# A change to a kernel

A Trainium2 kernel in raw Bass. Each change is traced through the code before it is run; then its result is given, and at the end why.

## The inputs

From the reference program:

~~~python
kernel_name = 'mk_recurrent_d2_jaxref_r8_9f4800'
~~~

The reference program's inputs, by name, type and shape:

~~~text
L0_attn_in_features: float32 [4, 1024, 128]
L0_attn_W_q: float32 [128, 128]
L0_attn_W_k: float32 [128, 128]
L0_attn_W_v: float32 [128, 128]
L0_attn_W_o: float32 [128, 128]
L0_ffn_W1: float32 [512, 128]
L0_ffn_b1: float32 [512]
L0_ffn_W2: float32 [128, 512]
L0_ffn_b2: float32 [128]
L0_ffn_scale: float32 []
L1_attn_Wq: float32 [128, 128]
L1_attn_Wk: float32 [128, 128]
L1_attn_Wv: float32 [128, 128]
L1_attn_Wg: float32 [128, 128]
L1_ffn_router_w: float32 [8, 128]
L1_ffn_router_b: float32 [8]
L1_ffn_fc1_w: float32 [8, 512, 128]
L1_ffn_fc1_b: float32 [8, 512]
L1_ffn_fc2_w: float32 [8, 128, 512]
L1_ffn_fc2_b: float32 [8, 128]
L1_ffn_layer_scale: float32 [8, 128]
~~~

## The kernel

This version passes the check below. Parts that the changes do not touch are left out, as marked.

~~~python
from contextlib import ExitStack
import numpy as np
import concourse.bass as bass
from concourse import mybir
F32 = mybir.dt.float32
BF16 = mybir.dt.bfloat16
I32 = mybir.dt.int32
ALU = mybir.AluOpType
ACT = mybir.ActivationFunctionType
AX = mybir.AxisListType
P = 128
B, S, D = 4, 1024, 128
# ... lines 13 to 15 left out
HALF = 512
FF = 512
FC = FF // P
# ... lines 19 to 49 left out
class Space:
# ... lines 51 to 57 left out
    def sb(self, name, shape, dt=F32):
        return self.stack.enter_context(self.nc.sbuf_tensor(name, shape, dt))
    def psum(self, name):
        return self.stack.enter_context(self.nc.psum_tensor(name, [P, 8, HALF], F32))
    def sem(self, name):
        return self.stack.enter_context(self.nc.semaphore(name))
def slot_width(slot):
    c, jt = slot
    return HALF * (c + 1) - max(HALF * c, P * jt)
def max_width(t, c):
    return min(HALF, P * (t + 1) - HALF * c)
def packs(w):
# ... lines 70 to 76 stand in the diff
            score(i)
        for part in range(2):
            for _, _, causal in both:
                if causal:
                    causal(i, part)
class Groups:
    def __init__(self, m):
# ... lines 84 to 89 left out
        self.max_done, self.max_read = m.sem("max_doneB"), m.sem("max_readB")
# ... lines 91 to 93 left out
    def fill_maximum(self, nc, s, unit, bank, done):
        heads, t, c = unit
        w, (choose, hide, _) = max_width(t, c), self.masks
        rows = lambda hq: slice(ROWS * (hq % 2), ROWS * (hq % 2) + ROWS)
        def score(i):
            r, a, to = rows(heads[i]), heads[i] // 2, w * i
            ins = nc.tensor.matmul(bank[:, to:to + w], self.q[r, s, a, t * P:t * P + P],
                                   self.k[r, s, a, HALF * c:HALF * c + w], start=True, stop=(c < t // 4))
            if c < t // 4:
                ins.then_inc(done, 1)
        def causal(i, part):
            r, to = rows(heads[i]), w * (i + 1)
            ins = nc.tensor.matmul(bank[:, to - P + ROWS * part:to], choose[r, part, :], hide[r, part, ROWS * part:P],
                                   start=False, stop=(part == 1))
            if part == 1 and i == len(heads) - 1:
                ins.then_inc(done, 1)
        return len(heads), score, None if c < t // 4 else causal
    def read_maximum(self, nc, par, unit, bank):
        heads, t, c = unit
        w = max_width(t, c)
        table, col = (self.mx, t) if c == 0 else (self.mx2, t - 4)
        if len(heads) == 1:
            dst, src = table[:, par, heads[0] % 2, heads[0] // 2, col:col + 1], bank[:, 0:w]
        else:
            dst, src = table[:, par, heads[0] % 2, :, col], bank[:, 0:2 * w].rearrange("p (a w) -> p a w", w=w)
        return nc.vector.tensor_reduce(dst, src, AX.X, ALU.max)
# ... lines 120 to 122 left out
        for half in range(2):
# ... lines 124 to 127 left out
        for half in range(2):
# ... lines 129 to 133 left out
class SecondLayer:
    def __init__(self, m, kept_until):
# ... lines 136 to 143 left out
        self.headT, self.last_out = m.sb("headTC", [P, S]), m.sb("last_outC", [P, HALF])
        self.stat, self.mom, self.held = m.sb("statC", [P, NT, 6]), m.sb("momC", [P, NT, 2]), m.sb("heldC", [P, 1])
        self.var, self.rstd = m.sb("varC", [P, NT]), m.sb("rstdC", [P, NT])
        self.xnT = m.sb("xnTC", [P, 2, S])
        self.x1, self.xn = m.sb("x1C", [P, NT, D]), m.sb("xnC", [P, NT, D])
        names = ("const init den_loaded rden_ready rden_stored in_loaded heads_loaded gated head_ready s_done x1_half x1_ready stats "
                 "moments var_ready rstd_ready xn_ready turned xnT_ready").split()
# ... lines 151 to 162 left out
def store_heads(sp, A, x, c, held, stored):
    b, s = divmod(x, QUADS)
    for hq in range(4):
        sp.dma_start(A["o0"][b, 4 * s + hq, :, c * HALF:(c + 1) * HALF], held[VW * hq:VW * hq + 2 * DH, :]).then_inc(stored[c], 16)
# ... lines 167 to 214 left out
        self.causal, self.before, self.rank = m.sb("causalD", [P, P]), m.sb("beforeR", [P, P], BF16), m.sb("rankR", [P, NE])
# ... lines 216 to 219 left out
class ExpertBuffers:
    def __init__(self, m):
        self.ident = m.sb("identE", [P, P])
        self.x = m.sb("xE", [P, BUFS, SLOT_TILES, ROW])
        self.fc1, self.fc2 = m.sb("fc1E", [P, BUFS, FF]), m.sb("fc2E", [P, BUFS, FC, D])
        self.b1, self.b2, self.ls = m.sb("b1E", [P, BUFS, FC]), m.sb("b2E", [P, BUFS, D]), m.sb("lsE", [P, BUFS, D])
# ... lines 226 to 245 left out
def project_and_ffn(nc, A, groups, kept_until):
    LOW, HIGH = slice(0, P // 2), slice(P // 2, P)
    with Space(nc) as m:
        ps = m.psum("psA")
# ... lines 250 to 252 left out
        w1, w2 = m.sb("w1A", [P, FF]), m.sb("w2A", [P, FC, P])
        b1, b2 = m.sb("b1A", [P, FC]), m.sb("b2A", [P, D])
        scale = m.sb("scaleA", [P, 1])
        first = m.sb("firstA", [P, 8 * D])
        eps, power = m.sb("epsA", [P, NT]), m.sb("powA", [P, NT])
        warm = m.sb("warmA", [P, NT])
        x = m.sb("xA", [P, NT, D])
        stat, mom, held = m.sb("statA", [P, NT, 6]), m.sb("momA", [P, NT, 2]), m.sb("heldA", [P, 1])
        var, rstd, shift = m.sb("varA", [P, NT]), m.sb("rstdA", [P, NT]), m.sb("shiftA", [P, NT])
        xn, xnT = m.sb("xnA", [P, NT, D]), m.sb("xnTA", [P, 2, S])
# ... lines 263 to 269 stand in the diff
        vaug = m.sb("vaugA", [P, 2, NT, H, VC])
        u = m.sb("uA", [P, 2, NT, D])
        loaded, ready = m.sem("constA"), m.sem("initA")
        x_loaded, stats, moments = m.sem("x_loadedA"), m.sem("statsA"), m.sem("momentsA")
        var_ready, rstd_ready, shift_ready, xn_ready = (m.sem(n) for n in ("var_readyA", "rstd_readyA", "shift_readyA", "xn_readyA"))
        turned, xnT_ready = m.sem("turnedA"), m.sem("xnT_readyA")
        projected, v_done, v_kept = m.sem("projectedA"), m.sem("v_doneA"), m.sem("v_keptA")
        first_moved, odd_ready, w_ready = m.sem("first_movedA"), m.sem("odd_readyA"), m.sem("w_readyA")
        terms_ready, roped_ready = m.sem("terms_readyA"), m.sem("roped_readyA")
        hi_ready, rest_ready = m.sem("hi_readyA"), m.sem("rest_readyA")
        mid_ready, lo_ready = m.sem("mid_readyA"), m.sem("lo_readyA")
# ... lines 281 to 287 stand in the diff
        fours = [slice(4 * half, 4 * half + 4) for half in range(2)]
        with nc.Block() as block:
            @block.sync
            def _(sp):
                def load(b):
                    sp.dma_start(x[:, :, :], A["x"][b].rearrange("(t p) c -> p t c", p=P)).then_inc(x_loaded, 16)
                def store_parts(b, name, part):
# ... lines 295 to 339 left out
            def _(dve):
# ... lines 341 to 349 left out
                def rope(b, half):
                    dve.wait_ge(roped_ready, 2 * b + half + 1)
                    dve.wait_ge(projected, 2 * b + half + 1)
                    for j in range(2):
                        V.tensor_tensor(terms[:, half, 2 * j, :], ps[:, 4 + j, :], cos[:, halves[half]], ALU.mult)
                        for source, target in ((LOW, HIGH), (HIGH, LOW)):
                            ins = V.tensor_tensor(terms[target, half, 2 * j + 1, :], ps[source, 4 + j, :], sin[source, halves[half]],
                                                  ALU.mult)
                    ins.then_inc(terms_ready, 1)
                def weights(b):
# ... lines 360 to 374 stand in the diff
                    if half == 0 and b >= 2:
                        dve.wait_ge(stored[b % 2], 16 * STORES * (b // 2))
# ... lines 377 to 382 stand in the diff
                    V.memset(aug[:, i, :], float(i)).then_inc(ready, 1)
                statistics(0)
                groups.clear(V, groups.q)
                groups.clear(V, groups.k)
                dve.wait_ge(loaded, 16 * (len(consts) + 2))
                for b in range(B):
                    if b:
                        add_bias(b - 1, 0)
# ... lines 391 to 409 stand in the diff
                pool.sem_inc(roped_ready, 2)
                def deviation(b):
                    pool.wait_ge(moments, NT * (b + 1))
                    nc.gpsimd.tensor_scalar(shift[:, :], mom[:, :, 0], -1.0, None, ALU.mult).then_inc(shift_ready, 1)
                    nc.gpsimd.tensor_tensor(var[:, :], mom[:, :, 1], eps[:, :], ALU.add).then_inc(var_ready, 1)
                    pool.wait_ge(var_ready, b + 1)
                    nc.gpsimd.tensor_tensor(rstd[:, :], var[:, :], power[:, :], ALU.pow).then_inc(rstd_ready, 1)
# ... lines 417 to 419 left out
                def rope(b, half):
                    pool.wait_ge(terms_ready, 2 * b + half + 1)
                    for j in range(2):
                        ins = nc.gpsimd.tensor_tensor(roped[:, j, halves[half]], terms[:, half, 2 * j, :],
                                                      terms[:, half, 2 * j + 1, :], ALU.add)
                    ins.then_inc(roped_ready, 1)
                def remainder(b, half):
                    pool.wait_ge(hi_ready, 2 * b + half + 1)
                    for j in range(2):
                        ins = nc.gpsimd.tensor_tensor(rest[:, j, halves[half]], roped[:, j, halves[half]],
                                                      hi[:, b % 2, j, halves[half]], ALU.subtract)
                    ins.then_inc(rest_ready, 1)
                def last_part(b, half):
                    pool.wait_ge(mid_ready, 2 * b + half + 1)
                    for j in range(2):
                        ins = nc.gpsimd.tensor_tensor(lo[:, b % 2, j, halves[half]], rest[:, j, halves[half]],
                                                      mid[:, b % 2, j, halves[half]], ALU.subtract)
# ... lines 437 to 450 left out
            def _(act):
# ... lines 452 to 464 left out
                def columns(b):
                    for half in range(2):
                        act.wait_ge(turned, 2 * b + half + 1)
                        nc.scalar.copy(xnT[:, b % 2, halves[half]], ps[:, 4 + half, :]).then_inc(xnT_ready, 1)
# ... lines 469 to 475 left out
                def first_part(b, half):
                    act.wait_ge(roped_ready, 2 * b + half + 3)
                    nc.scalar.copy(hi[:, b % 2, :, halves[half]], roped[:, :, halves[half]]).then_inc(hi_ready, 1)
                def second_part(b, half):
                    act.wait_ge(rest_ready, 2 * b + half + 1)
                    nc.scalar.copy(mid[:, b % 2, :, halves[half]], rest[:, :, halves[half]]).then_inc(mid_ready, 1)
                def gelu(b, half):
                    for c in range(FC):
                        act.wait_ge(h_done, 2 * FC * b + FC * half + c + 1)
                        if half == 1 and c == 0:
                            act.wait_ge(u_done, 2 * b + 1)
# ... lines 487 to 512 left out
            @block.tensor
            def _(pe):
                def turn_rows(b):
                    for t in range(NT):
                        pe.wait_ge(xn_ready, NT * b + t + 1)
                        ins = nc.tensor.transpose(ps[:, 4 + t // 4, (t % 4) * P:(t % 4) * P + P], xn[:, t, :], ident[:, :])
                        if t % 4 == 3:
# ... lines 520 to 525 stand in the diff
                    for t in range(NT):
                        ins = nc.tensor.matmul(ps[:, 6 + t // 4, (t % 4) * P:(t % 4) * P + P], xnT[:, b % 2, t * P:t * P + P],
                                               w_proj[:, 2, :], start=True, stop=True)
                        if t % 4 == 3:
                            ins.then_inc(v_done, 1)
                def two_maxima(n):
# ... lines 532 to 567 stand in the diff
                    pe.wait_ge(w_ready, b + 1)
                    feed_forward(b, 0)
# ... lines 570 to 576 stand in the diff
                        pe.wait_ge(terms_ready, 2 * b + 3)
                        project(b + 1, 1)
                        pe.wait_ge(u_ready, 2 * b + 2)
                        values(b + 1)
def attention(nc, A, groups, second, kept_until):
    NQ = B * QUADS
    slots = [(0, 0), (0, 1), (0, 3), (0, 2), (1, 0), (1, 2), (1, 4), (1, 5), (1, 3), (1, 7), (1, 6), (1, 1)]
    units = MAX_UNITS
    steps = [(j, heads) for j, slot in enumerate(slots) for heads in packs(slot_width(slot))]
    assert [max_width(t, c) for _, t, c in units[16:] + units[:16]] == [slot_width(slots[j]) for j, _ in steps]
    UNITS, SLOTS_B = len(units), len(slots)
# ... lines 588 to 593 left out
        first = [(x + 2, g) for g in range(AHEAD)]
        after = [(x + 1, g) for g in range(AHEAD, UNITS)] + first[:DELAY] + [(x + 1, None)] + first[DELAY:]
# ... lines 596 to 599 left out
    assert order[:EARLY] == [(0, g) for g in range(EARLY)]
# ... lines 601 to 610 left out
    with Space(nc) as m:
        ps = m.psum("psB")
# ... lines 613 to 622 left out
        out = [m.sb("outB", [P, HALF]), second.last_out]
        v = m.sb("vB", [P, QUADS, NT * 4 * VC + VW - VC])
        probs = m.sb("probsB", [P, DEEP, HALF])
# ... lines 626 to 628 left out
        max_done, max_read, combined, split = groups.max_done, groups.max_read, m.sem("combinedB"), m.sem("splitB")
# ... lines 630 to 632 left out
        halves = [slice(HALF * i, HALF * i + HALF) for i in range(2)]
        fours = [slice(4 * i, 4 * i + 4) for i in range(2)]
        half = [slice(ROWS * i, ROWS * i + ROWS) for i in range(2)]
        with nc.Block() as block:
            @block.sync
            def _(sp):
                def load_values(x):
                    b, s = divmod(x, QUADS)
                    sp.dma_start(v[:, s, 0:NT * 4 * VC].rearrange("p (t f) -> p t f", t=NT), A["v0"][b].rearrange(
                        "p (t f) -> p t f", t=NT)[:, :, s * 4 * VC:(s + 1) * 4 * VC]).then_inc(in_loaded[s], 16)
# ... lines 643 to 661 left out
                for x in range(GROUPS_AHEAD + 1):
                    load_values(x)
                sp.wait_ge(max_read, place_of[0, None] + 1)
                place(0)
                for x in range(GROUPS_AHEAD + 1, QUADS):
                    groups.load_first(sp, A, 0, x)
                    load_values(x)
                for x in range(NQ):
# ... lines 670 to 676 left out
                    if x + 1 < NQ:
                        sp.wait_ge(max_read, place_of[x + 1, None] + 1)
# ... lines 679 to 699 left out
                    if x + QUADS < NQ:
                        sp.wait_ge(pv_done, SLOTS_B * (x + 1))
                        groups.load_first(sp, A, *divmod(x + QUADS, QUADS))
                        load_values(x + QUADS)
            @block.vector
            def _(dve):
# ... lines 706 to 708 left out
                for n, (x, g) in list(enumerate(order))[EARLY:]:
                    if n == EARLY + AHEAD:
# ... lines 711 to 716 left out
                    dve.wait_ge(max_done, n + 1)
                    if g is None:
                        if x >= 2:
                            dve.wait_ge(neg_placed[par], PLACED * (x // 2))
                        nc.vector.tensor_copy(neg[:, par, :], mxb[n % RING][0:64, 0:P]).then_inc(max_read, 1)
                        continue
                    groups.read_maximum(nc, par, units[g], mxb[n % RING]).then_inc(max_read, 1)
                    if g == UNITS - 1:
                        dve.wait_ge(max_read, n + 1)
# ... lines 726 to 729 left out
                for half_of in halves:
# ... lines 731 to 740 left out
                for part, t4 in enumerate(fours):
                    dve.wait_ge(g2["x1_half"], part + 1)
                    nc.vector.tensor_tensor(x1[:, t4, :], x1[:, t4, :], second.x[:, t4, :], ALU.add).then_inc(g2["x1_ready"], 1)
# ... lines 744 to 756 left out
            def _(pool):
# ... lines 758 to 785 left out
                nc.gpsimd.tensor_tensor(second.var[:, :], second.mom[:, :, 1], second.eps[:, :], ALU.add).then_inc(g2["var_ready"], 1)
# ... lines 787 to 789 left out
            def _(act):
# ... lines 791 to 799 left out
                for x in range(NQ):
                    for e, (j, heads) in enumerate(steps):
# ... lines 802 to 812 left out
                        if x == NQ - 1 and e == TURN_AT + 2:
                            for part, half_of in enumerate(halves):
                                act.wait_ge(g2["turned"], part + 1)
                                nc.scalar.copy(second.xnT[:, 0, half_of], ps[:, part, :]).then_inc(g2["xnT_ready"], 1)
                keep(NQ - 1, 1)
            @block.tensor
            def _(pe):
                def turn_over(x):
                    n = place_of[x, None]
                    pe.wait_ge(max_read, n - RING + 1)
                    pe.wait_ge(split, 4 * (x + 1))
                    pe.wait_ge(loaded, 16 + 1)
                    nc.tensor.transpose(mxb[n % RING][0:64, 0:P], parts[:, x % 2, :, :].rearrange("p a r -> p (a r)"),
                                        ident[:, :]).then_inc(max_done, 1)
                def for_maximum(x, g):
                    n = place_of[x, g]
                    s = x % QUADS
                    if n >= RING:
                        pe.wait_ge(max_read, n - RING + 1)
                    if g == 0 and x >= GROUPS_AHEAD:
                        pe.wait_ge(in_loaded[s], LOADS * (x // QUADS + 1))
                    return groups.fill_maximum(nc, s, units[g], mxb[n % RING], max_done)
                def for_products(x, e):
# ... lines 836 to 838 left out
                    i0 = max(HALF * c, P * jt)
# ... lines 840 to 843 left out
                    elif n >= WIDER:
                        pe.wait_ge(max_read, len(order))
# ... lines 846 to 861 left out
                def products(x, j):
# ... lines 863 to 870 left out
                    for hq in range(4):
                        at, heads = next((e, heads) for e, (jj, heads) in enumerate(steps) if jj == j and hq in heads)
                        to = offset(heads, hq, w)
                        ins = nc.tensor.matmul(pv[VW * hq:VW * hq + VW, HALF - w:HALF], v[:, s, VC * (4 * jt + hq):VC * (4 * jt + hq) + VW],
# ... lines 875 to 880 left out
                def output_projection():
                    pe.wait_ge(g2["const"], 16 * 7)
                    pe.wait_ge(max_read, len(order))
# ... lines 884 to 897 left out
                for x, g in prologue[EARLY:]:
                    if g is None:
                        turn_over(x)
                    else:
                        side_by_side(for_maximum(x, g))
                waiting = []
                for x in range(NQ):
                    todo = stream(x)
                    pe.wait_ge(neg_placed[x % 2], PLACED * (x // 2 + 1))
                    for e, (j, heads) in enumerate(steps):
# ... lines 908 to 912 left out
                        side_by_side(*both)
# ... lines 914 to 924 left out
def between_layers(nc, A, groups, L, second, order, kept_until, last_parts):
    with Space(nc) as m:
        ps = m.psum("psC")
# ... lines 928 to 931 left out
        stat, mom, held, var, rstd, xn, xnT = (second.stat, second.mom, second.held, second.var, second.rstd, second.xn, second.xnT)
# ... lines 933 to 936 left out
        terms = m.sb("termsC", [P, 2, 4, HALF])
# ... lines 938 to 947 left out
        halves = [slice(half * HALF, half * HALF + HALF) for half in range(2)]
# ... lines 949 to 951 left out
        with nc.Block() as block:
            @block.sync
            def _(sp):
# ... lines 955 to 964 left out
                def pair(it, last):
                    x1_out = [[as_held(A[n][bass.ds(it * 2 + i + 1, 1)]) for n in ("x1", "xn1")]
                              for i in range(1 if last else 2)]
                    here = [bass.ds(it * 2 + i, 1) for i in range(2)]
                    vd, gd = [as_held(A["v1"][at]) for at in here], [as_held(A["g1"][at]) for at in here]
# ... lines 970 to 979 left out
                    if last:
# ... lines 981 to 988 left out
                    for i in range(2):
# ... lines 990 to 992 left out
                        if not last:
# ... lines 994 to 996 left out
                        if not last or i == 0:
# ... lines 998 to 1006 left out
                        if not last or i == 0:
# ... lines 1008 to 1017 left out
            def _(dve):
# ... lines 1019 to 1023 left out
                def heads(at):
                    dve.wait_ge(g["heads_loaded"], at(LOADS, LOADS))
                    for half, c in enumerate(halves):
                        nc.vector.tensor_tensor(headT[:, c], oT[:, c], scale[:, c], ALU.mult).then_inc(g["head_ready"], 1)
                def residual(at):
# ... lines 1029 to 1035 left out
                    for half, t4 in enumerate(fours):
                        dve.wait_ge(g["x1_half"], at(2, half + 1))
                        nc.vector.tensor_tensor(x1[:, t4, :], x1[:, t4, :], x[:, t4, :], ALU.add).then_inc(g["x1_ready"], 1)
# ... lines 1039 to 1047 left out
                    nc.vector.tensor_scalar(var[:, :], mom[:, :, 1], LN_EPS, None, ALU.add).then_inc(g["var_ready"], 1)
                    nc.vector.tensor_scalar(shift[:, :], mom[:, :, 0], -1.0, None, ALU.mult).then_inc(g["shift_ready"], 1)
                def pair(it, last):
                    for i in range(2):
                        at, ahead = turn(it, i), turn(it, i + 1)
                        def rope(half):
                            dve.wait_ge(g["roped_ready"], at(2, half + 1))
                            dve.wait_ge(g["projected"], at(2, half + 1))
                            for j in range(4):
                                ins = nc.vector.tensor_tensor(terms[:, half, j, :], ps[:, 2 + j, :], tables[:, j, halves[half]],
# ... lines 1058 to 1070 left out
                        nc.vector.tensor_tensor(L[:, NT * b:NT * b + NT, :], ps[:, 0, 0:NT * NE].rearrange("p (t e) -> p t e", e=NE),
                                                b_router[:, None, :].broadcast_to((P, NT, NE)),
                                                ALU.add).then_inc(g["logits_ready"], 1)
# ... lines 1074 to 1083 left out
            def _(pool):
# ... lines 1085 to 1093 left out
                def pair(it, last):
                    for i in range(2):
                        at = turn(it, i)
                        def rope(half):
# ... lines 1098 to 1100 left out
                            for j, ready in ((1, "k_roped"), (0, "roped_ready")):
                                nc.gpsimd.tensor_tensor(roped[:, j, halves[half]], terms[:, half, 2 * j, :],
                                                        terms[:, half, 2 * j + 1, :], ALU.add).then_inc(g[ready], 1)
                        rope(0)
                        if not last or i == 0:
                            deviation(turn(it, i + 1))
                        rope(1)
                        for half, c in enumerate(halves):
# ... lines 1109 to 1112 left out
                        for half, c in enumerate(halves if not last or i == 0 else ()):
# ... lines 1114 to 1121 left out
            def _(act):
# ... lines 1123 to 1125 left out
                def columns(at, i, half):
                    act.wait_ge(g["turned"], at(2, half + 1))
                    nc.scalar.copy(xnT[:, i, halves[half]], ps[:, half, :]).then_inc(g["xnT_ready"], 1)
                def pair(it, last):
                    for i in range(2):
                        at, ahead = turn(it, i), turn(it, i + 1)
                        def first_part(half):
                            act.wait_ge(g["roped_ready"], at(2, half + 3))
                            nc.scalar.copy(hi[i][:, :, halves[half]], roped[:, :, halves[half]]).then_inc(g["hi_ready"], 1)
                        def second_part(half):
                            act.wait_ge(g["rest_ready"], at(2, half + 1))
                            nc.scalar.copy(mid[i][:, :, halves[half]], rest[:, :, halves[half]]).then_inc(g["mid_ready"], 1)
                        if not last or i == 0:
# ... lines 1139 to 1151 left out
                        if not last or i == 0:
# ... lines 1153 to 1160 left out
                        for half in range(2 if not last or i == 0 else 0):
# ... lines 1162 to 1165 left out
                        for half in range(2):
                            act.wait_ge(g["inter_done"], at(2, half + 1))
                            nc.scalar.copy(inter[:, i, halves[half]], ps[:, 4 + half, :]).then_inc(g["inter_kept"], 1)
# ... lines 1169 to 1172 left out
            def _(pe):
# ... lines 1174 to 1188 left out
                def project(b, half):
                    for j in range(4):
                        if b and half == 0 and j >= 2:
                            pe.wait_ge(g["inter_kept"], 2 * b + j - 2)
                        ins = nc.tensor.matmul(ps[:, 2 + j, :], w_proj[:, j, :], xnT[:, b % 2, halves[half]], start=True, stop=True)
                    ins.then_inc(g["projected"], 1)
# ... lines 1195 to 1203 left out
                def by_token(b, j):
                    for t in range(NT):
                        if j == 1 and t % 4 == 0:
                            pe.wait_ge(g["v_kept"], 2 * b + t // 4 + 1)
                        ins = nc.tensor.matmul(place(6, t), xnT[:, b % 2, t * P:t * P + P], w_vg[:, j, :], start=True, stop=True)
                        if t % 4 == 3:
                            ins.then_inc(g["vg_done"], 1)
                pe.wait_ge(g["xnT_ready"], 2)
                project(0, 0)
                for b in range(B):
                    it, i = divmod(b, 2)
                    ahead = turn(it, i + 1)
                    pe.wait_ge(g["xnT_ready"], 2 * b + 2)
# ... lines 1217 to 1221 left out
                    project(b, 1)
# ... lines 1223 to 1225 left out
                    for t in range(NT):
                        ins = nc.tensor.matmul(ps[:, 0, t * NE:t * NE + NE], xnT[:, i, t * P:t * P + P], w_router[:, :],
# ... lines 1228 to 1253 left out
                    if b + 1 < B:
                        pe.wait_ge(g["xnT_ready"], 2 * b + 4)
                        project(b + 1, 0)
def routing(nc, A, m, counts, L, order):
    TK = 2 * NTILES
    before, rank, loaded = order.before, order.rank, order.loaded
# ... lines 1260 to 1266 left out
    first = m.sb("firstR", [P, 2, NTILES])
    chosen = m.sb("chosenR", [P, 2, NTILES, NE])
    both, winv = m.sb("bothR", [P, NTILES]), m.sb("winvR", [P, NTILES])
# ... lines 1270 to 1287 left out
    def count_tokens(pe, banks, filled):
# ... lines 1289 to 1291 left out
        nc.tensor.matmul(banks[:, 0:HALF], before[:, :], rhs, start=True, stop=True)
        nc.tensor.matmul(banks[:, HALF:2 * HALF], ones_b[:, :], rhs, start=True, stop=True).then_inc(filled, 1)
    def choose(dve, counts_read, counts_at):
        V = nc.vector
# ... lines 1296 to 1316 left out
        link(V.tensor_reduce(total[:, :], e[:, :, :], AX.X, ALU.add))
# ... lines 1318 to 1325 left out
        for kk in range(2):
# ... lines 1327 to 1341 left out
            if kk == 0:
                ready()
                link(V.scalar_tensor_tensor(p[1][:, :, :], chosen[:, 0], -2.0, p[0][:, :, :], ALU.mult, ALU.add))
                yield
        ready()
        link(V.tensor_tensor(both[:, :], best[:, 0, :], best[:, 1, :], ALU.add))
        yield
        ready()
        link(V.tensor_scalar(both[:, :], both[:, :], TOP_EPS, None, ALU.add))
# ... lines 1351 to 1370 left out
        for x in range(NE):
            ins = V.tensor_tensor_scan(upto[:, :, x], ones[:, :], tile_n[:, :, x], 0.0, ALU.mult, ALU.add)
# ... lines 1373 to 1379 left out
        link(V.tensor_tensor(pos[:, :, :], pos[:, :, :], inside, ALU.add))
# ... lines 1381 to 1385 left out
        link(V.tensor_reduce(own[:, :], pos[:, :, :], AX.X, ALU.add))
# ... lines 1387 to 1392 left out
        link(V.scalar_tensor_tensor(slot[:, :], flat2[1], -float(SLOTS), own[:, :], ALU.mult, ALU.add))
        yield
        ready()
        link(V.tensor_scalar(slot[:, :], slot[:, :], float(NE * SLOTS - NO_SLOT), None, ALU.add))
# ... lines 1397 to 1401 left out
        V.tensor_scalar(flat2[4], slot[:, :], float(NO_SLOT), None, ALU.add).then_inc(routed, 1)
# ... lines 1403 to 1408 left out
class LastBanks:
    def __init__(self, m):
        self.out, self.sums = m.sb("outD", [P, BANKS_KEPT, HALF]), m.sb("sumsD", [P, QUADS, 4 * (NT - 1)])
    def store_inside(self, sp, A, g, stored):
        b, s, first = g // QUADS, g % QUADS, 4 * (g % 2)
# ... lines 1414 to 1426 left out
def retention(nc, A, groups, L, order, expert, kept_until, last_parts, last_banks):
# ... lines 1428 to 1440 left out
        half = (i + 1) % 2
# ... lines 1442 to 1445 left out
    with Space(nc) as m:
        ps = m.psum("psD")
# ... lines 1448 to 1455 left out
        counts = m.sb("countsD", [P, 2, HALF])
# ... lines 1457 to 1460 left out
        cleared, v_loaded = m.sem("clearedD"), [m.sem(f"v_loadedD{i}") for i in range(2)]
# ... lines 1462 to 1470 left out
            return 4 * (group // 2) - (1 if group % 2 == 0 else 0)
        def scores_before(beat):
            return beat + (1 if beat > COUNT_AT else 0)
        def masked_at(tile):
            return PIECES * (tile // NT) + (2, 6, 11, 15)[tile % NT // 2] + 1
        with nc.Block() as block:
            @block.sync
# ... lines 1478 to 1484 stand in the diff
                kept_until.wait_second(sp)
                load_values(1)
                sp.dma_start(token[:, :, :], A["token"].rearrange("b p k -> p b k")).then_inc(x_loaded, 16)
                for b in range(B):
                    if b == 2:
                        sp.wait_ge(last_parts.ready, 1)
# ... lines 1491 to 1494 left out
                for n in range(BANKS):
# ... lines 1496 to 1515 left out
                    if n % (4 * QUADS) == 0 and n and n // (4 * QUADS) + 1 < B:
                        sp.wait_ge(po_done, 2 * n)
                        load_values(n // (4 * QUADS) + 1)
            @block.vector
            def _(dve):
                V = nc.vector
                route = choose(dve, score_read, COUNT_AT + 1)
                def add_magnitudes(n, s, units):
                    src, at = piece_bank[n % PIECE_RING], 0
                    for hq, t in units:
                        unit = 4 * (t - 1) + hq
                        ins = V.tensor_reduce(sums[:, s, unit:unit + 1], src[:, at:at + P * t], AX.X, ALU.add,
# ... lines 1528 to 1564 left out
            def _(pool):
# ... lines 1566 to 1576 left out
                    b, kk, t = i // (2 * NT), i // NT % 2, i % NT
                    pool.indirect_dma_start(A["slot_x"], bass.IndirectOffsetOnAxis(ap=index[:, kk, NT * b + t:NT * b + t + 1], axis=0),
                                            x[b][:, kk, t, :], None, bounds_check=ALL_SLOTS - 1, oob_is_err=False).then_inc(scattered, 16)
                label_rows()
                for i in range(2 * NT * B):
                    pool.wait_ge(piece_read, PIECES * FIRST_SCATTER + PIECES // SCATTERS * i + 1)
                    scatter(i)
# ... lines 1584 to 1589 stand in the diff
                    nc.scalar.activation(src, src, ACT.Abs, accum_out=sums[:, s, unit:unit + 1]).then_inc(score_read, 1)
                def keep_counts(n):
                    act.wait_ge(score_filled, n + 1)
                    nc.scalar.copy(counts[:, :, :].rearrange("p b f -> p (b f)"), score[n % SCORE_RING]).then_inc(score_read, 1)
                def magnitude(tile):
                    act.wait_ge(piece_read, masked_at(tile))
                    if tile == 0:
# ... lines 1597 to 1628 left out
            def _(pe):
# ... lines 1630 to 1634 left out
                def wide_part(n, s, hq, t, part):
                    r, cols = rows_of(hq % 2), slice(HALF * part, min(HALF * part + HALF, P * t))
# ... lines 1637 to 1660 left out
                def inside(tile):
# ... lines 1662 to 1664 left out
                    if tile % (NT * QUADS) == 0:
                        pe.wait_ge(v_loaded[b % 2], 16 * (b // 2 + 1))
# ... lines 1667 to 1720 left out
def experts_and_finish(nc, A, groups, expert, kept_until, last_parts, last_banks):
# ... lines 1722 to 1724 left out
    GELUS = 2 * FC
    with Space(nc) as m:
        ps = m.psum("psE")
# ... lines 1728 to 1733 left out
        xT, hT = m.sb("xTE", [P, 2, SLOTS]), m.sb("hTE", [P, FC, SLOTS])
# ... lines 1735 to 1759 left out
        with nc.Block() as block:
# ... lines 1761 to 1810 left out
            def _(pe):
# ... lines 1812 to 1831 left out
                for e in range(NE):
# ... lines 1833 to 1850 left out
                    for t in range(SLOT_TILES):
                        at = last_at[t] if e == NE - 1 else ps[:, 6 + t // 4, (t % 4) * P:(t % 4) * P + P]
                        for c in range(FC):
                            ins = nc.tensor.matmul(at, hT[:, c, t * P:t * P + P], fc2[:, i, c, :], start=(c == 0), stop=(c == FC - 1))
# ... lines 1855 to 1893 left out
            def _(dve):
                V = nc.vector
                V.memset(warm[:, :], 0.0).then_inc(den_step, 1)
                def add_retention(b):
# ... lines 1898 to 1900 left out
                    V.tensor_tensor(outT[:, :], inter[:, b % 2, :], intra[:, b % 2, :], ALU.add).then_inc(summed, 1)
                def denominators(b):
# ... lines 1903 to 1910 left out
                    V.tensor_tensor(later, later, sums[:, b % 2].rearrange("p q u h -> p u q h"), ALU.add).then_inc(den_step, 1)
# ... lines 1912 to 1924 left out
                def mean_squares(b):
# ... lines 1926 to 1929 left out
                    V.tensor_reduce(ms[:, :], sq[:, :, :].rearrange("p t (h d) -> p (t h) d", d=DH), AX.X,
                                    ALU.add).then_inc(ret_step, 1)
                    dve.wait_ge(ret_step, first + 2)
                    V.tensor_scalar(ms[:, :], ms[:, :], 1.0 / DH, RMS_EPS, ALU.mult, ALU.add).then_inc(ret_step, 1)
                def gate_retention(b):
# ... lines 1935 to 1942 left out
                    V.tensor_scalar(square[:, :], square[:, :], -0.5, 1.5, ALU.mult, ALU.add).then_inc(ret_step, 1)
# ... lines 1944 to 1952 left out
                def add_bias(e, part):
# ... lines 1954 to 1959 left out
                    V.tensor_tensor(y[:, t4, :], ps[:, 6 + part, 0:n * D].rearrange("p (t c) -> p t c", c=D),
                                    b2[:, e % BUFS, None, :].broadcast_to((P, n, D)), ALU.add).then_inc(y_biased, 1)
                def weigh(e, part):
# ... lines 1963 to 1975 left out
                    for t in range(t4.start, t4.stop):
                        V.scalar_tensor_tensor(z[:, e % 2, t, :], scaled[:, t, :], x[:, e % BUFS, t, D:D + 1], shared[:, e % 2, t, :],
                                               ALU.mult, ALU.add).then_inc(z_ready, 1)
                def last_expert():
# ... lines 1980 to 1987 left out
                    for t in range(SLOT_TILES):
                        dve.wait_ge(y_done, first + t + 1)
                        V.tensor_tensor(y[:, t, :], last_at[t], b2[:, i, :], ALU.add).then_inc(y_biased, 1)
# ... lines 1991 to 1993 left out
                        V.scalar_tensor_tensor(z[:, at, t, :], scaled[:, t, :], x[:, i, t, D:D + 1], shared[:, at, t, :],
                                               ALU.mult, ALU.add).then_inc(z_ready, 1)
# ... lines 1996 to 2012 left out
                def join(b):
                    dve.wait_ge(rows_in[b], rows_before[b] + 32)
                    V.tensor_tensor(rows[0][:, b], rows[0][:, b], rows[1][:, b], ALU.add).then_inc(moe_ready, 1)
                def result(b):
# ... lines 2017 to 2020 left out
                    for half, t4 in enumerate(fours):
                        dve.wait_ge(prod_ready, 2 * b + half + 1)
                        V.tensor_tensor(res[:, b, t4, :], rows[1][:, b, t4, :], x1[:, b, t4, :], ALU.add).then_inc(done, 1)
# ... lines 2024 to 2031 left out
        groups, order, logits, kept_until = Groups(m), TokenOrder(m), m.sb("logits", [P, NTILES, NE]), KeptUntil(m)
# ... lines 2033 to 2075 left out
def layouts(inp):
# ... lines 2077 to 2079 left out
    chunks = lambda w: np.ascontiguousarray(w.T.reshape(FC, P, -1).transpose(1, 0, 2))
    x = t["L0_attn_in_features"]
    wq, wk, wv = (t["L0_attn_W_" + n].T for n in "qkv")
    q1, k1, v1, g1 = (t["L1_attn_W" + n] for n in "qkvg")
    return {
# ... lines 2085 to 2087 left out
        "b1c": t["L0_ffn_b1"].reshape(FC, P).T, "b2": t["L0_ffn_b2"][None, :],
        "scale": t["L0_ffn_scale"].reshape(1, 1),
        "w_outT": t["L0_attn_W_o"].T,
        "w_proj1": np.stack([q1, q1[:, swap], k1, k1[:, swap]], axis=1), "w_vg1": np.stack([v1, g1], axis=1),
        "w_routerT": t["L1_ffn_router_w"].T, "b_router": t["L1_ffn_router_b"][None, :],
        "fc1T": t["L1_ffn_fc1_w"].transpose(0, 2, 1),
        "fc2T": t["L1_ffn_fc2_w"].transpose(0, 2, 1).reshape(NE, FC, P, D).transpose(0, 2, 1, 3),
        "fc1_b": t["L1_ffn_fc1_b"].reshape(NE, FC, P).transpose(0, 2, 1),
        "fc2_b": t["L1_ffn_fc2_b"], "ls": t["L1_ffn_layer_scale"],
    }
SCRATCH = {
    "q0": ([B, ROWS0, H, S], BF16), "k0": ([B, ROWS0, H, S], BF16), "v0": ([B, P, NT * H * VC], F32), "first": ([B, 1, 8 * D], F32),
    "u": ([B + 1, S, D], F32), "o0": ([B, H, 2 * DH, S], F32), "rden": ([B, H, S], F32),
    "x1": ([B, P, NT * D], F32), "xn1": ([B, P, NT * D], F32), "v1": ([B, P, NT * D], F32), "g1": ([B, P, NT * D], F32),
# ... lines 2102 to 2107 left out
    A = {n: nc.dram_tensor(n, a.shape, mybir.dt.from_np(a.dtype), kind="ExternalInput").ap() for n, a in arrays.items()}
    for n, (shape, dt) in SCRATCH.items():
        A[n] = nc.dram_tensor(n, shape, dt).ap()
# ... lines 2111 to 2120 left out
~~~

## The check

Each version is built for the chip and then run in the instruction-level simulator with its race detector on. The run must end, and the outputs must be finite and agree with the reference within bounds. A version can fail by a data race, a semaphore race, a deadlock, NaN or inf, wrong values, a read of memory that it has not written, or a refusal by the build. The simulator fills memory that was never written with NaN and refuses most reads of bytes that still belong to an earlier tile. The race detector takes semaphore waits and drains, with what follows from them, as order. Queue order serves between TensorE's matmuls and transposes, except in the row-tile case below; on another engine it does not order a compute instruction's write after an earlier compute instruction's read, whatever the distance. It also counts as data races, when nothing orders them, two engines on one PSUM bank and 32-partition quadrant, reads included; two matmuls from different row tiles of one tiling mode into one bank and quadrant; and two Pool instructions in which different Q7 cores both read or both write the same 16 partitions, the cores being counted from each operand's start partition. A wait on an engine's compute instruction covers its earlier compute instructions. Most reads of SBUF or PSUM bytes last written under another tensor's name are refused, padding included.

## Change 1, to the kernel above

~~~diff
--- before.py
+++ after.py
@@ -70,7 +70,7 @@
     return [(0, 2), (1, 3)] if 2 * w <= HALF else [(hq,) for hq in range(4)]
 MAX_TILES = [(2, 0), (4, 0), (0, 0), (1, 0), (5, 0), (3, 0), (6, 1), (4, 1), (5, 1), (6, 0), (7, 0), (7, 1)]
 MAX_UNITS = [(tuple(hq ^ 1 for hq in heads), t, c) for t, c in MAX_TILES for heads in packs(max_width(t, c))]
-EARLY = 24
+EARLY, EARLIEST = 32, 8
 def side_by_side(*both):
     for i in range(both[0][0]):
         for _, score, _ in both:
@@ -263,7 +263,7 @@
         terms = m.sb("termsA", [P, 2, 4, HALF])
         roped, rest = m.sb("ropedA", [P, 2, S]), m.sb("restA", [P, 2, S])
         odd = m.sb("oddA", [P, 8])
-        w1e, w2e = m.sb("w1eA", [P, FF]), m.sb("w2eA", [P, FC, P])
+        w1e, w2e = m.sb("w1eA", [P, 2, FF]), m.sb("w2eA", [P, 2, FC, P])
         hT = m.sb("hTA", [P, FC, HALF])
         aug = m.sb("augA", [2 * H, 2, S], BF16)
         hi, mid, lo = (m.sb(n, [P, 2, 2, S], BF16) for n in ("hiA", "midA", "loA"))
@@ -281,7 +281,7 @@
         h_done, gelu_done, u_done, u_ready = (m.sem(n) for n in ("h_doneA", "gelu_doneA", "u_doneA", "u_readyA"))
         stored, aug_stored = kept_until.rows_stored, m.sem("aug_storedA")
         STORES = 15
-        early_banks = [ps[:, i, :] for i in (0, 1, 4, 5)]
+        early_bank = [ps[:, n % 2, :] for n in range(EARLIEST)] + [ps[:, (0, 1, 4, 5)[n % 4], :] for n in range(EARLIEST, EARLY)]
         consts = [(ident, A["ident"]), (w_proj, A["w_proj0"]), (cos, A["cos0"]), (sin, A["sin0"]),
                   (w1, A["w1T"]), (w2, A["w2T"]), (b1, A["b1c"])]
         halves = [slice(half * HALF, half * HALF + HALF) for half in range(2)]
@@ -360,15 +360,15 @@
                     dve.wait_ge(xnT_ready, 2 * b + 1)
                     V.tensor_scalar(odd[:, :], xnT[:, b % 2, 2:18:2], scale[:, 0:1], None, ALU.mult).then_inc(odd_ready, 1)
                     dve.wait_ge(first_moved, 32 * (b + 1))
-                    if b:
-                        dve.wait_ge(u_done, 2 * b)
+                    if b >= 2:
+                        dve.wait_ge(u_done, 2 * b - 2)
                     dve.wait_ge(odd_ready, b + 1)
                     for j in range(4):
                         c = slice(j * P, j * P + P)
-                        V.scalar_tensor_tensor(w1e[:, c], first[:, c], odd[:, j:j + 1], w1[:, c], ALU.mult, ALU.add)
+                        V.scalar_tensor_tensor(w1e[:, b % 2, c], first[:, c], odd[:, j:j + 1], w1[:, c], ALU.mult, ALU.add)
                     for j in range(4):
                         o = slice(j * 32, j * 32 + 32)
-                        ins = V.scalar_tensor_tensor(w2e[:, :, o], first[:, HALF + j * P:HALF + j * P + P].rearrange("p (r q) -> p q r", q=FC),
+                        ins = V.scalar_tensor_tensor(w2e[:, b % 2, :, o], first[:, HALF + j * P:HALF + j * P + P].rearrange("p (r q) -> p q r", q=FC),
                                                      odd[:, 4 + j:5 + j], w2[:, :, o], ALU.mult, ALU.add)
                     ins.then_inc(w_ready, 1)
                 def add_bias(b, half):
@@ -377,6 +377,10 @@
                     dve.wait_ge(u_done, 2 * b + half + 1)
                     V.tensor_tensor(u[:, b % 2, fours[half], :], ps[:, 6 + half, :].rearrange("p (t c) -> p t c", c=D),
                                     b2[:, None, :].broadcast_to((P, 4, D)), ALU.add).then_inc(u_ready, 1)
+                def read_early(first, last):
+                    for n in range(first, last):
+                        dve.wait_ge(groups.max_done, n + 1)
+                        groups.read_maximum(nc, 0, MAX_UNITS[n], early_bank[n]).then_inc(groups.max_read, 1)
                 V.memset(eps[:, :], LN_EPS).then_inc(ready, 1)
                 V.memset(power[:, :], -0.5).then_inc(ready, 1)
                 for i in range(2):
@@ -391,19 +395,18 @@
                     if b == 0:
                         weights(b)
                     rope(b, 0)
+                    if b:
+                        weights(b)
                     if b + 1 < B:
                         statistics(b + 1)
+                    if b == B - 1:
+                        read_early(0, EARLIEST)
                     if b:
                         add_bias(b - 1, 1)
-                        weights(b)
                     rope(b, 1)
-                def read_early(first, last):
-                    for n in range(first, last):
-                        dve.wait_ge(groups.max_done, n + 1)
-                        groups.read_maximum(nc, 0, MAX_UNITS[n], early_banks[n % 4]).then_inc(groups.max_read, 1)
-                read_early(0, EARLY // 2)
+                read_early(EARLIEST, EARLIEST + 12)
                 add_bias(B - 1, 0)
-                read_early(EARLY // 2, EARLY)
+                read_early(EARLIEST + 12, EARLY)
                 add_bias(B - 1, 1)
             @block.gpsimd
             def _(pool):
@@ -520,6 +523,7 @@
                             ins.then_inc(turned, 1)
                 def project(b, half):
                     for j in range(2):
+                        pe.wait_ge(xnT_ready, 2 * b + (1 + j if half == 0 else 2))
                         ins = nc.tensor.matmul(ps[:, 4 + j, :], w_proj[:, j, :], xnT[:, b % 2, halves[half]], start=True, stop=True)
                     ins.then_inc(projected, 1)
                 def values(b):
@@ -532,36 +536,39 @@
                     if n == 0:
                         pe.wait_ge(groups.masks_loaded, 48)
                         pe.wait_ge(groups.loaded[0], 64)
-                    if n == 2:
+                    if n == EARLIEST + 2:
                         pe.wait_ge(terms_ready, 2 * B)
-                    if n >= 4:
-                        pe.wait_ge(groups.max_read, n - 2)
-                    side_by_side(*(groups.fill_maximum(nc, 0, MAX_UNITS[i], early_banks[i % 4], groups.max_done) for i in (n, n + 1)))
+                    if n:
+                        pe.wait_ge(groups.max_read, n if n <= EARLIEST else n - 2)
+                    side_by_side(*(groups.fill_maximum(nc, 0, MAX_UNITS[i], early_bank[i], groups.max_done) for i in (n, n + 1)))
                 def feed_forward(b, half):
                     first = 2 * FC * b + FC * half
                     for c in range(FC):
+                        if b == B - 2 and half == 1 and c % 2:
+                            two_maxima(c - 1)
                         if b == B - 1 and half == 1:
-                            two_maxima(8 + 2 * c)
+                            two_maxima(EARLIEST + 8 + 2 * c)
                         if first + c >= 2:
                             pe.wait_ge(gelu_done, first + c - 1)
-                        nc.tensor.matmul(ps[:, 2 + c % 2, :], w1e[:, c * P:c * P + P], xnT[:, b % 2, halves[half]],
+                        nc.tensor.matmul(ps[:, 2 + c % 2, :], w1e[:, b % 2, c * P:c * P + P], xnT[:, b % 2, halves[half]],
                                          start=True, stop=True).then_inc(h_done, 1)
                     if b == half == 0:
                         pe.wait_ge(terms_ready, 1)
                         project(0, 1)
                     pe.wait_ge(v_kept, 2 * b + half + 1)
                     for t in range(4):
+                        if b == B - 2 and half == 1 and t % 2:
+                            two_maxima(4 + t - 1)
                         if b == B - 1:
-                            two_maxima(16 * half + 2 * t)
+                            two_maxima(EARLIEST + 16 * half + 2 * t)
                         for c in range(FC):
                             if t == 0:
                                 pe.wait_ge(gelu_done, first + c + 1)
                             ins = nc.tensor.matmul(ps[:, 6 + half, t * P:t * P + P], hT[:, c, t * P:t * P + P],
-                                                   w2e[:, c, :], start=(c == 0), stop=(c == FC - 1))
+                                                   w2e[:, b % 2, c, :], start=(c == 0), stop=(c == FC - 1))
                     ins.then_inc(u_done, 1)
                 pe.wait_ge(loaded, 16 * (len(consts) + 2))
                 turn_rows(0)
-                pe.wait_ge(xnT_ready, 2)
                 project(0, 0)
                 values(0)
                 for b in range(B):
@@ -570,7 +577,6 @@
                     if b + 1 < B:
                         pe.wait_ge(terms_ready, 2 * b + 2)
                         turn_rows(b + 1)
-                        pe.wait_ge(xnT_ready, 2 * b + 4)
                         project(b + 1, 0)
                     feed_forward(b, 1)
                     if b + 1 < B:
@@ -1478,7 +1484,6 @@
             def _(sp):
                 def load_values(b):
                     sp.dma_start(v[:, b % 2, :, 0:D], A["v1"][b].rearrange("p (t c) -> p t c", c=D)).then_inc(v_loaded[b % 2], 16)
-                load_values(0)
                 for s in range(GROUPS_AHEAD, QUADS):
                     groups.load_second(sp, A, 0, s)
                 last_parts.store(sp, A, "mid", last_parts.mid)
@@ -1584,6 +1589,7 @@
                 pool.wait_ge(scattered, 16 * 2 * NT * B)
             @block.scalar
             def _(act):
+                act.dma_start(v[:, 0, :, 0:D], A["v1"][0].rearrange("p (t c) -> p t c", c=D)).then_inc(v_loaded[0], 16)
                 def add_wide(n, s, hq, t):
                     act.wait_ge(score_filled, n + 1)
                     src, unit = score[n % SCORE_RING][:, 0:P * t], 4 * (t - 1) + hq
~~~

### Trace

1. Hunks in order:
- `EARLY` goes 24 to 32 and `EARLIEST` = 8 is added.
- `w1e` and `w2e` gain a slot dimension, +4 KiB per partition together.
- `early_bank` is a list: n<8 uses banks 0,1; n=8..31 uses (0,1,4,5)[n%4].
- `weights(b)` waits `u_done` 2b-2 from b=2 on and writes slot b%2.
- `read_early` moves up as a definition.
- The DVE loop puts `weights(b)` before `statistics(b+1)` and `add_bias(b-1,1)`, and reads units 0..7 at b=3.
- `project` takes in the `xnT_ready` waits, and two outer waits go.
- `two_maxima` and `feed_forward` get new numbering, and pairs 0,2,4,6 move into `feed_forward(2,1)`.
- The load of `v[:, 0]` moves from SP to ACT in `retention`.

2. Is there a unit 31? `packs` gives 2 units for w<=256, else 4. The widths of `MAX_TILES` are 384,512,128,256,512,512,384,128,256,512,512,512. The counts are 4+4+2+2+4+4+4+2+2+4+4+4 = 40. Boundaries fall on even numbers, so both members of a pair have the same shape. `range(both[0][0])` fits.

3. Does the numbering cover 0..31 once? `feed_forward(2,1)`: c=1,3 give 0,2; t=1,3 give 4,6. `feed_forward(3,0)`: t=0..3 give 8,10,12,14. `feed_forward(3,1)`: c gives 16..22 and t gives 24..30. All 16 pairs appear once, in order.

4. Bank reuse. n=2 writes banks 0,1 after `max_read` 2; n=4 after 4; n=6 after 6; n=8 after 8. n=10 takes banks 4,5 and waits `max_read` 8, harmless, plus `terms_ready` 8. The latter is `rope(3,1)`, the last DVE reader of banks 4,5. n=12 takes banks 0,1 after 10, so units 8,9 are read. n=14 takes banks 4,5 after 12. n=30 waits 28, so units 26,27 are read. The DVE reads the same `early_bank[n]`. Banks 0,1 meet no printed user at b=2: turns and projections take 4,5, hidden values 2,3, outputs 6,7.

5. Row tiles. Even n always carries odd heads (1 or 3, or the pair (1,3)) and odd n even heads. Bank 0 therefore sees one row tile and bank 1 the other, and the two running side by side are in different banks.

6. Can PE and DVE lock at b=3? Before `read_early(0, 8)` the DVE needs `u_done` 5 (`feed_forward(2,0)`), `projected` 7 (`project(3,0)`, issued before `feed_forward(2,1)`), `xnT_ready` 7, `u_done` 4 and `first_moved` 128. No printed PE work for these lies behind `two_maxima(2)`. The DVE then reads 0..7, and `add_bias(2,1)` waits `u_done` 6, which PE reaches once `max_read` 6 is met. `rope(3,1)` needs `projected` 8; PE issues it after `terms_ready` 7 from `rope(3,0)`, already done. `values(3)` gets `u_ready` 6.

7. The tail: `read_early(8, 20)` needs pair 18, at c=1 of `feed_forward(3,1)`, which waits `max_read` 16. `add_bias(3,0)` needs `u_done` 7, already given. Pair 22 waits 20, given before that bias; pair 24 waits 22, given after it. `add_bias(3,1)` comes after all 32. No cycle.

8. Could the movers of `first`, or the loads for `groups.loaded[0]`, sit behind `u_ready` 6 or a later gelu on their queue? That would close a ring, since `weights(3)` and units 0..7 now precede `add_bias(2,1)`. Lines 295 to 339 and 487 to 512 are left out, so this remains open.

9. Slots of `w1e`. b=0 writes slot 0, b=1 slot 1 with no wait on a fresh slot. b=2 waits `u_done` 2: both halves of b=0 finished, and TensorE completes matmuls in order, as the Trainium skill states in TensorE: Matmul & The Clock Gate. b=3 waits 4, which is both halves of b=1. PE reads after `w_ready` b+1 from slot b%2.

10. `odd` is rewritten in `weights(b)` before the `u_done` wait. Does it overtake the scalar reads of `weights(b-1)`? `add_bias(b-1,0)` comes first and waits `u_done` 2b-1. PE signalled that only after `pe.wait_ge(w_ready, b + 1)` for batch b-1, that is `w_ready` b. This orders it although `add_bias(b-1,1)` no longer precedes. The guard of the DMA into `first` is unseen; `w_ready` still follows the last read of it.

11. `xnT` slot b%2 is rewritten by `columns(b+2)` after `turned`, whose transposes follow `terms_ready` 2b+4, from `rope(b+1,1)`. `weights(b)` is earlier on the DVE, and its `odd_ready` wait makes the read of `xnT` complete.

12. `project(b,0)`: j=0 writes bank 4 and waits 2b+1, the ACT copy of bank 4. j=1 writes bank 5 and waits 2b+2. Operand `xnT[..., halves[0]]` is ready at 2b+1. `values(0)` follows the wait for 2. `project(b,1)` waits 2b+2. No bank is touched while ACT reads it.

13. Attention phase. `order[:EARLY]` must be (0,0)..(0,31); with 40 units that looks natural, and a printed `assert` demands it. `prologue[EARLY:]` and the DVE enumeration both start at 32, so `max_done` and `max_read` continue from 32. The work at `n == EARLY + AHEAD` moves 8 places later; its body is left out and it must still precede whatever waits on it.

14. Retention load. ACT issues it under the same semaphore with +16, and an ACT DMA is hardware-generated, a plain copy without cast. `load_values(2)` adds to `v_loaded[0]` after SP waits `po_done` 2n, n=4*QUADS, which follows PE's wait for 16, so increments do not mix. SP had no printed wait before its own load at the top. The handover from the earlier phase rests on that phase's own waits for its DMAs, which are in left-out lines, and on the block end. No printed line shows ACT seeing less than SP there.

15. Space: +4 KiB in the first phase; group tables and `vaug` widths are unseen, so no total can be formed.

16. Weighing: printed banks, counts and slots agree everywhere. The riskiest new access is unit 2 overwriting bank 0 during `feed_forward(2,1)`, closed by `pe.wait_ge(groups.max_read, n if n <= EARLIEST else n - 2)`. What remains is a possible ring through unseen DMA queues or the shifted point `EARLY + AHEAD`, a deadlock if present. The forecast is a pass.

Verdict before the run: it passes the check (chance of passing: 70 in 100).

### Result

The version passed the check. It also gave the right result on a Trainium2 chip.

## Why change 1 passed

A near version failed with a data race:

~~~text
PsumBankConflict: PSUM bank conflict (core 0): Activation READ(psA) and the earlier PE WRITE(psA) both use PSUM bank 5, partitions 0-31, and nothing orders them: the earlier instruction is PE instruction #10 and engine Activation is only synchronized with PE instructions through #8.
Prior Instruction I-785 :  PE Matmult out=[dt.float32@psA_set+2560:[[4096, 128], [1, 512]]] in=[dt.float32@xnTA_set:[[2048, 128], [1, 512]], dt.float32@w_projA_set+128:[[384, 128], [1, 128]]] start_tensor_calc=True stop_tensor_calc=True tile_size=(128, 128) tile_position=(0, 0)  update:S[projectedA]++1
[cut]
~~~

From that version to this one:

~~~diff
--- before.py
+++ after.py
@@ -524,4 +524,5 @@
                 def project(b, half):
                     for j in range(2):
+                        pe.wait_ge(xnT_ready, 2 * b + (1 + j if half == 0 else 2))
                         ins = nc.tensor.matmul(ps[:, 4 + j, :], w_proj[:, j, :], xnT[:, b % 2, halves[half]], start=True, stop=True)
                     ins.then_inc(projected, 1)
@@ -569,7 +570,5 @@
                 pe.wait_ge(loaded, 16 * (len(consts) + 2))
                 turn_rows(0)
-                pe.wait_ge(xnT_ready, 1)
                 project(0, 0)
-                pe.wait_ge(xnT_ready, 2)
                 values(0)
                 for b in range(B):
@@ -579,10 +578,8 @@
                         pe.wait_ge(terms_ready, 2 * b + 2)
                         turn_rows(b + 1)
-                        pe.wait_ge(xnT_ready, 2 * b + 3)
                         project(b + 1, 0)
                     feed_forward(b, 1)
                     if b + 1 < B:
                         pe.wait_ge(terms_ready, 2 * b + 3)
-                        pe.wait_ge(xnT_ready, 2 * b + 4)
                         project(b + 1, 1)
                         pe.wait_ge(u_ready, 2 * b + 2)
~~~

The easiest place to break is the first-half projection. `turn_rows(b)` fills banks 4 and 5, and ACT empties them one after the other in `columns`: the first copy takes `xnT_ready` to 2b+1, the second to 2b+2. `project(b, 0)` then overwrites bank 4 at j=0 and bank 5 at j=1, although both matmuls read only the first half of `xnT`.

The guard is `pe.wait_ge(xnT_ready, 2 * b + (1 + j if half == 0 else 2))`: j=1 waits 2b+2, so the write to bank 5 follows ACT's read of it.

The near version had one wait, `pe.wait_ge(xnT_ready, 1)` or `2 * b + 3`, before both matmuls. Its message names I-785, PE #10: offset 2560 = 5 * 512, so bank 5, and `w_projA_set+128`, so j=1. Eight transposes are PE #1 to #8 and j=0 is #9. ACT was synchronized only through #8, the last transpose, so nothing ordered its bank 5 read against #10.

The deciding rule is in the check's text and the message: two engines on one bank and quadrant need an order. The Trainium skill's PSUM page adds that a real overlap raises a collision error on trn2. The early maxima hold through `pe.wait_ge(groups.max_read, n if n <= EARLIEST else n - 2)` and, for the first in banks 4 and 5, `pe.wait_ge(terms_ready, 2 * B)`.

The trace in hindsight. The forecast was right. Step 12 decided it: it tied j=1 to bank 5 and the wait for 2b+2, exactly the pair in the near version's message. Step 16 ranked unit 2 overwriting bank 0 as riskiest; its guard, `max_read` 2, holds too.

Recounted: 40 units, pairs 0 to 30 once each, `terms_ready` 8, `u_done` 2 and 4 for the `w1e` slots.

Steps 8, 13, 14 and 15 rested on left-out lines: the DMA queues, the work at `EARLY + AHEAD`, the handover before the ACT load, and the space total. The pass settles these for the check: no ring, no race, and the build fits. The chip run gave the right result.

To carry over. When one semaphore wait before several matmuls is loosened to the operand they read, check each matmul's output bank as well: the wait may also have protected another engine's read of that bank.
